# A change to a kernel

A Trainium2 kernel in raw Bass. Each change is traced through the code before it is run; then its result is given, and at the end why.

## The inputs

From the reference program:

~~~python
kernel_name = 'mk_dlrm_tower_d1_rec_r8_325c94'
~~~

The reference program's inputs, by name, type and shape:

~~~text
dense_ctx: float32 [2048, 16]
ids: int32 [2048, 40]
tbl_0: float32 [12500, 64]
tbl_1: float32 [1250, 64]
tbl_2: float32 [1250, 64]
tbl_3: float32 [125000, 64]
tbl_4: float32 [1250, 64]
tbl_5: float32 [12500, 64]
tbl_6: float32 [125000, 64]
tbl_7: float32 [1000, 64]
tbl_8: float32 [1000, 64]
tbl_9: float32 [125000, 64]
tbl_10: float32 [12500, 64]
tbl_11: float32 [1250, 64]
tbl_12: float32 [12500, 64]
tbl_13: float32 [1250, 64]
tbl_14: float32 [1000, 64]
tbl_15: float32 [1250, 64]
tbl_16: float32 [1250, 64]
tbl_17: float32 [1250, 64]
tbl_18: float32 [1250, 64]
tbl_19: float32 [1250, 64]
tbl_20: float32 [1000, 64]
tbl_21: float32 [1000, 64]
tbl_22: float32 [1250, 64]
tbl_23: float32 [1000, 64]
tbl_24: float32 [1250, 64]
tbl_25: float32 [12500, 64]
tbl_26: float32 [12500, 64]
tbl_27: float32 [1250, 64]
tbl_28: float32 [1250, 64]
tbl_29: float32 [12500, 64]
tbl_30: float32 [1250, 64]
tbl_31: float32 [1000, 64]
tbl_32: float32 [1000, 64]
tbl_33: float32 [1000, 64]
tbl_34: float32 [1000, 64]
tbl_35: float32 [1250, 64]
tbl_36: float32 [1250, 64]
tbl_37: float32 [1000, 64]
tbl_38: float32 [1000, 64]
tbl_39: float32 [1250, 64]
W_top1: float32 [796, 512]
b_top1: float32 [512]
W_top2: float32 [512, 256]
b_top2: float32 [256]
W_top3: float32 [256, 1]
L0_rec_W: float32 [780, 64, 64]
~~~

## The kernel

This version passes the check below.

~~~python
import concourse.bass as bass
import concourse.mybir as mybir
import numpy as np
from contextlib import ExitStack
B, F, D, DENSE = 2048, 40, 64, 16
N1, N2 = 512, 256
P128 = 128
GROUPS = 2
GB = B // GROUPS
HALF = 512
CHUNKS = GB // HALF
TILES = GB // P128
PAIRS = F // 2
def block_list():
    out = []
    for k in reversed(range(PAIRS)):
        for i in (2 * k + 1, 2 * k):
            out += [(i, jp) for jp in range(PAIRS - 1, k, -1)]
        out.append((2 * k, k))
    return out
BLOCKS = block_list()
NB = len(BLOCKS)
QUADS = NB // 4
ZQ = 16
ZT = -(-QUADS // ZQ)
DENSE_ROW = 16
W_COLS = 2 * D
LOAD_BLOCKS = 8
FIELDS = F - 1
START = {}
for _n, (_i, _jp) in enumerate(BLOCKS):
    START.setdefault(_i, _n)
COUNT = {i: sum(1 for a, _ in BLOCKS if a == i) for i in START}
def mlp_slot(g, what, k):
    quad = g * QUADS + QUADS - 3 + {"w1": 0, "h1": 1, "h2": 2}[what]
    return 4 * (quad % (P_SLOTS // 4)) + k
def z_place(n, half):
    q, strip = n // 4, n % 4
    return 32 * strip + 2 * (q % ZQ) + half, q // ZQ
U_SLOTS, P_SLOTS, WF_SLOTS, WQ_SLOTS = 3, 12, 2, 3
MLP_STEPS = N1 // P128 + N2 // P128 + 1
RED_LAG = 6
DVE_QUADS = 22
DIRECT = 10
def tr_at(g, r):
    if r < 2:
        return g * NB - 6 + 2 * r
    if g == 0 and r < DIRECT:
        return r * r - r
    return g * NB + max((r - 1) ** 2, r * r - r - 4)
def mlp_at(g, m):
    return g * NB + NB + (-0.55 + 0.001 * m if m < 4 else (0.2, 1.2, 3.2)[m - 4])
def pe_order():
    steps = []
    for g in range(GROUPS):
        for r in range(PAIRS):
            steps.append((tr_at(g, r) - 0.5, ("tr", g, r)))
        for n in range(NB):
            steps.append((g * NB + n, ("main", g, n)))
        for q in range(QUADS):
            at = g * NB + 4 * q + RED_LAG + 0.2
            steps.append((min(at, g * NB + NB - 0.6), ("red", g, q)))
        steps.append((g * NB + NB - 0.601, ("early", g, 0)))
        for m in range(MLP_STEPS):
            steps.append((mlp_at(g, m), ("mlp", g, m)))
    return [s for _, s in sorted(steps, key=lambda x: x[0])]
PE_STEPS = pe_order()
U_USES = [("mlp",) + s[1:] if s[0] == "early" else s for s in PE_STEPS if s[0] != "red" and s[::2] != ("mlp", 0)]
U_AT = {s: k for k, s in enumerate(U_USES)}
def field_seq(g, f):
    return g * FIELDS + (FIELDS - 1 - f)
def hi_key(g, f):
    if f >= FIELDS - 2 and (g or f == FIELDS - 1):
        return g * NB - 0.57 + 0.001 * (FIELDS - 1 - f)
    if g and START[f + 1] == 4:
        return g * NB + 3.45
    return g * NB + START[f + 1] + min(0.5 * COUNT[f + 1], 3.0) + 0.1
def act_order():
    steps = []
    for g in range(GROUPS):
        for r in range(PAIRS):
            steps.append((tr_at(g, r) - 0.4, ("v", g, r)))
        for f in range(FIELDS):
            steps.append((hi_key(g, f), ("hi", g, f)))
        for q in range(QUADS):
            first = g == 0 and q < WQ_SLOTS
            steps.append((-20 + q if first else g * NB + 4 * q - 8, ("wh", g, q)))
        for t in range(ZT):
            q = min(ZQ * (t + 1), QUADS) - 1
            steps.append((min(g * NB + 4 * q + RED_LAG + 0.5, g * NB + NB - 0.58), ("z", g, t)))
        for m in range(MLP_STEPS):
            steps.append((mlp_at(g, m) + (0, 0, 0, 0, 0.3, 2.0, 0.3)[m], ("mlp", g, m)))
    return [s for _, s in sorted(steps, key=lambda x: x[0])]
def dve_order():
    steps = []
    for g in range(GROUPS):
        for n in range(NB):
            steps.append((g * NB + n, ("mul", g, n)))
        for q in range(DVE_QUADS if g == 0 else 0):
            steps.append((-19.5 + q if q < WQ_SLOTS else 4 * q - 7.5, ("wl", g, q)))
        for f in range(FIELDS):
            steps.append((max(hi_key(g, f) + 0.05, g * NB - 0.01) - 0.00001 * f, ("lo", g, f)))
    return [s for _, s in sorted(steps, key=lambda x: x[0])]
def sp_order():
    steps = []
    for g in range(GROUPS):
        for r in range(0 if g else DIRECT, PAIRS):
            before = tr_at(g, r - 1) if r else g * NB - 8
            steps.append((max(before + 0.3, tr_at(g, r) - 8), ("nat", g, r)))
        for f in range(FIELDS):
            if f >= FIELDS - 2:
                at = tr_at(g, PAIRS - 1 - f // 2) + 0.7 - 0.001 * f
            else:
                at = max(hi_key(g, f + 2) + 0.07, g * NB + 0.001, tr_at(g, PAIRS - 1 - f // 2) - 0.3)
            steps.append((at - 0.00001 * f, ("dup", g, f)))
        for c in range(NB // LOAD_BLOCKS):
            at = g * NB + LOAD_BLOCKS * c - 19
            steps.append((min(at, -18) if g == 0 and c < 2 else at, ("w", g, c)))
        steps.append((g * NB + NB - 5.5, ("w1", g, 0)))
    return [s for _, s in sorted(steps, key=lambda x: x[0])]
NEAR, FAR, RAMP, SLOPE = 1.5, 2.5, 8, 0.1
PACE, START_PACE = 3.5, 110
def pool_order():
    total = GROUPS * PAIRS * TILES * 2
    steps, done = [], 0
    for w in range(DVE_QUADS, GROUPS * QUADS):
        g, q = divmod(w, QUADS)
        ahead = min(NEAR + max(0, w - RAMP) * SLOPE, FAR)
        pairs = min(max(4 * q - 7.75, 0.25) ** 0.5 + ahead, PAIRS)
        need = int((g * PAIRS + pairs) * TILES * 2) + 2
        if w >= 30:
            need = max(need, int(PACE * w + START_PACE))
        need = min(need, total)
        steps += [("gather", x) for x in range(done, need)]
        done = max(done, need)
        steps.append(("wl", w))
    return steps
STAGE_TILES = 4
UNIT = STAGE_TILES * 2
def build(nc, ids, tables, dense_t, w_blocks, w1, b1, w2, b2, w3, y):
    fp32, fp32r, i32 = mybir.dt.float32, mybir.dt.float32r, mybir.dt.int32
    ALU = mybir.AluOpType
    ACT = mybir.ActivationFunctionType
    emb = nc.dram_tensor("emb_scratch", [GROUPS, PAIRS, GB, P128], fp32, kind="Internal").ap()
    ctx = ExitStack()
    with ctx:
        def sb(name, shape, dt=fp32):
            return ctx.enter_context(nc.sbuf_tensor(name, shape, dt))
        def sem(name):
            return ctx.enter_context(nc.semaphore(name))
        V = sb("V", [P128, PAIRS, GB])
        dup = sb("dup", [P128, 2, GB])
        hl = sb("hl", [P128, 2, GB], fp32r)
        wf = sb("wf", [P128, WF_SLOTS, LOAD_BLOCKS * W_COLS])
        wh = sb("wh", [P128, WQ_SLOTS, 4 * W_COLS], fp32r)
        wl = sb("wl", [P128, WQ_SLOTS, 4 * W_COLS], fp32r)
        P = sb("P", [P128, P_SLOTS, GB])
        z = sb("z", [P128, ZT, GB])
        w2s = sb("w2s", [P128, N1 // P128, N2])
        w3s = sb("w3s", [P128, N2 // P128])
        b1s = sb("b1s", [P128, N1 // P128])
        b2s = sb("b2s", [P128, N2 // P128])
        stage = sb("stage", [P128, 2, STAGE_TILES, P128])
        nat = sb("nat", [P128, TILES, P128])
        idx = sb("idx", [P128, GROUPS * TILES, F], i32)
        ident = sb("ident", [P128, P128])
        sel = sb("sel", [P128, 62])
        def w1_in(g):
            k = mlp_slot(g, "w1", 0)
            return P[:, k:k + 4, :].rearrange("p s b -> p (s b)")[:, 0:ZT * N1].rearrange("p (t n) -> p t n", t=ZT)
        Ups = ctx.enter_context(nc.psum_tensor("Ups", [P128, U_SLOTS, GB], fp32))
        Zps = ctx.enter_context(nc.psum_tensor("Zps", [P128, GB], fp32))
        consts_loaded = sem("consts_loaded")
        idx_loaded = sem("idx_loaded")
        ident_zeroed = sem("ident_zeroed")
        ident_ready = sem("ident_ready")
        sel_zeroed = sem("sel_zeroed")
        sel_ready = sem("sel_ready")
        gathered = [sem("gathered0"), sem("gathered1")]
        direct_gathered = [sem(f"direct_gathered{n}") for n in range(4)]
        emb_written = [sem("emb_written0"), sem("emb_written1")]
        nat_loaded = sem("nat_loaded")
        dup_loaded = [sem("dup_loaded0"), sem("dup_loaded1")]
        wf_loaded = [sem("wf_loaded0"), sem("wf_loaded1")]
        w1_loaded = sem("w1_loaded")
        dense_loaded = sem("dense_loaded")
        tr_done = sem("tr_done")
        main_done = sem("main_done")
        red_done = sem("red_done")
        mlp_done = sem("mlp_done")
        mul_done = sem("mul_done")
        lo_done = sem("lo_done")
        v_done = sem("v_done")
        hi_done = sem("hi_done")
        wh_done = sem("wh_done")
        z_done = sem("z_done")
        mlp_out = sem("mlp_out")
        wl_done = sem("wl_done")
        y_written = sem("y_written")
        block = ctx.enter_context(nc.Block())
        def wait(eng, s, value):
            if value > 0:
                eng.wait_ge(s, value)
        @block.sync
        def _(sp):
            sp.dma_start(idx[:, :, :], ids).then_inc(idx_loaded, 16)
            for kind, g, x in sp_order():
                if (kind, g, x) == ("w", 0, 5):
                    for dst, src in (
                        (w2s[:, :, :], w2.rearrange("(k p) n -> p k n", p=P128)),
                        (w3s[:, :], w3),
                        (b1s[:, :], b1),
                        (b2s[:, :], b2),
                    ):
                        sp.dma_start(dst, src).then_inc(consts_loaded, 16)
                if kind == "w":
                    c = g * (NB // LOAD_BLOCKS) + x
                    wait(sp, wl_done, 2 * (c - 1))
                    wait(sp, wh_done, 2 * (c - 1))
                    for h in range(2):
                        sp.dma_start(wf[D * h:D * h + D, c % WF_SLOTS, :],
                                     w_blocks[:, x * LOAD_BLOCKS * W_COLS:(x + 1) * LOAD_BLOCKS * W_COLS]
                                     ).then_inc(wf_loaded[c % WF_SLOTS], 16)
                elif kind == "w1":
                    sp.wait_ge(red_done, g * QUADS + QUADS - 2)
                    sp.dma_start(w1_in(g), w1).then_inc(w1_loaded, 16)
                elif kind == "nat":
                    m = g * PAIRS + x
                    wait(sp, tr_done, m)
                    wait(sp, emb_written[0], 16 * (m - DIRECT + 1))
                    wait(sp, emb_written[1], 16 * (m - DIRECT + 1))
                    sp.dma_start(nat[:, :, :], emb[g, x].rearrange("(t p) c -> p t c", p=P128)
                                 ).then_inc(nat_loaded, 16)
                else:
                    s = field_seq(g, x)
                    wait(sp, lo_done, s - 1)
                    wait(sp, v_done, g * PAIRS + PAIRS - x // 2)
                    for h in range(2):
                        sp.dma_start(dup[D * h:D * h + D, s % 2, :],
                                     V[D * (x % 2):D * (x % 2) + D, x // 2, :]).then_inc(dup_loaded[s % 2], 16)
            sp.wait_ge(y_written, 16 * GROUPS)
        @block.gpsimd
        def _(pool):
            pool.memset(ident[:, :], 0.0).then_inc(ident_zeroed, 1)
            pool.wait_ge(ident_zeroed, 1)
            pool.affine_select(out=ident[:, :], in_=ident[:, :], compare_op=ALU.not_equal, fill=1.0, base=0,
                               pattern=[[-1, P128]], channel_multiplier=1).then_inc(ident_ready, 1)
            pool.wait_ge(idx_loaded, 16)
            n_units = GROUPS * PAIRS * 2
            def write_out(u):
                g, rest = divmod(u, PAIRS * 2)
                r, h = divmod(rest, 2)
                pool.wait_ge(gathered[u % 2], 16 * UNIT * (u // 2 - DIRECT + 1))
                rows = slice(h * STAGE_TILES * P128, (h + 1) * STAGE_TILES * P128)
                pool.dma_start(emb[g, r, rows, :].rearrange("(t p) c -> p t c", p=P128), stage[:, u % 2, :, :]
                               ).then_inc(emb_written[u % 2], 16)
            for kind, x in pool_order():
                if kind == "gather":
                    u, k = divmod(x, UNIT)
                    g, rest = divmod(u, PAIRS * 2)
                    r, h = divmod(rest, 2)
                    t, f = k // 2, k % 2
                    direct = g == 0 and r < DIRECT
                    done = direct_gathered[u % 4] if direct else gathered[u % 2]
                    buf = nat[:, h * STAGE_TILES + t, :] if direct and r % 2 else stage[:, u % 2, t, :]
                    if k == 0 and h == 0 and direct and r >= 2:
                        pool.wait_ge(tr_done, r - 1)
                    if k == 0 and h == 0 and g == 0 and r == DIRECT:
                        pool.wait_ge(tr_done, DIRECT - 1)
                    if k == 0 and u >= 2 * DIRECT + 2:
                        pool.wait_ge(emb_written[u % 2], 16 * (u // 2 - DIRECT))
                    field = 2 * (PAIRS - 1 - r) + f
                    tile = g * TILES + h * STAGE_TILES + t
                    pool.indirect_dma_start(
                        out=buf[:, D * f:D * f + D], out_offset=None, in_=tables[field][:, :],
                        in_offset=bass.IndirectOffsetOnAxis(ap=idx[:, tile, field:field + 1], axis=0),
                    ).then_inc(done, 16)
                    if k == 1 and u > 2 * DIRECT:
                        write_out(u - 1)
                    if u == n_units - 1 and k == UNIT - 1:
                        write_out(u)
                else:
                    c = x // 2
                    if x == DVE_QUADS:
                        pool.wait_ge(wl_done, DVE_QUADS)
                    pool.wait_ge(wf_loaded[c % WF_SLOTS], 32 * (c // WF_SLOTS + 1))
                    pool.wait_ge(wh_done, x + 1)
                    wait(pool, main_done, 4 * (x - WQ_SLOTS + 1))
                    half = slice((x % 2) * 4 * W_COLS, (x % 2 + 1) * 4 * W_COLS)
                    pool.tensor_tensor(wl[:, x % WQ_SLOTS, :], wf[:, c % WF_SLOTS, half], wh[:, x % WQ_SLOTS, :],
                                       ALU.subtract).then_inc(wl_done, 1)
        @block.scalar
        def _(act):
            for kind, g, x in act_order():
                if kind == "v":
                    slot = U_AT[("tr", g, x)] % U_SLOTS
                    act.wait_ge(tr_done, g * PAIRS + x + 1)
                    if g:
                        act.wait_ge(mul_done, (g - 1) * NB + NB - PAIRS + x + 1)
                    act.copy(V[:, PAIRS - 1 - x, :], Ups[:, slot, :]).then_inc(v_done, 1)
                elif kind == "hi":
                    s = field_seq(g, x)
                    act.wait_ge(dup_loaded[s % 2], 32 * (s // 2 + 1))
                    if s >= 2:
                        g2, f2 = divmod(s - 2, FIELDS)
                        f2 = FIELDS - 1 - f2
                        act.wait_ge(main_done, g2 * NB + START[f2] + COUNT[f2])
                    act.copy(hl[:, s % 2, :], dup[:, s % 2, :]).then_inc(hi_done, 1)
                elif kind == "wh":
                    w = g * QUADS + x
                    c = w // 2
                    act.wait_ge(wf_loaded[c % WF_SLOTS], 32 * (c // WF_SLOTS + 1))
                    wait(act, main_done, 4 * (w - WQ_SLOTS + 1))
                    wait(act, wl_done, w - WQ_SLOTS + 1)
                    half = slice((w % 2) * 4 * W_COLS, (w % 2 + 1) * 4 * W_COLS)
                    act.copy(wh[:, w % WQ_SLOTS, :], wf[:, c % WF_SLOTS, half]).then_inc(wh_done, 1)
                elif kind == "z":
                    act.wait_ge(red_done, g * QUADS + min(ZQ * (x + 1), QUADS))
                    act.copy(z[:, x, :], Zps[:, :]).then_inc(z_done, 1)
                    if x == ZT - 1:
                        act.wait_ge(z_done, (g + 1) * ZT)
                        act.dma_start(z[DENSE_ROW:DENSE_ROW + DENSE, x, :],
                                      dense_t[:, g * GB:(g + 1) * GB]).then_inc(dense_loaded, 16)
                else:
                    slot = U_AT[("mlp", g, x)] % U_SLOTS
                    if g == 0 and x == 0:
                        act.wait_ge(consts_loaded, 16 * 4)
                    act.wait_ge(mlp_done, g * MLP_STEPS + x + 1)
                    if x < 4:
                        act.activation(P[:, mlp_slot(g, "h1", x), :], Ups[:, slot, :], ACT.Relu, bias=b1s[:, x:x + 1]
                                       ).then_inc(mlp_out, 1)
                    elif x < 6:
                        act.activation(P[:, mlp_slot(g, "h2", x - 4), :], Ups[:, slot, :], ACT.Relu, bias=b2s[:, x - 4:x - 3]
                                       ).then_inc(mlp_out, 1)
                    else:
                        act.copy(P[0:1, mlp_slot(g, "h2", 2), :], Ups[0:1, slot, :]).then_inc(mlp_out, 1)
                        act.wait_ge(mlp_out, (g + 1) * MLP_STEPS)
                        act.dma_start(y[g * GB:(g + 1) * GB, :].rearrange("n o -> o n"), P[0:1, mlp_slot(g, "h2", 2), :]
                                      ).then_inc(y_written, 16)
        @block.vector
        def _(dve):
            dve.memset(sel[:, :], 0.0).then_inc(sel_zeroed, 1)
            dve.wait_ge(sel_zeroed, 1)
            dve.memset(sel[0:D, 30:31], 1.0).then_inc(sel_ready, 1)
            dve.memset(sel[D:P128, 31:32], 1.0).then_inc(sel_ready, 1)
            for kind, g, x in dve_order():
                if kind == "mul":
                    n = g * NB + x
                    slot = U_AT[("main", g, x)] % U_SLOTS
                    dve.wait_ge(main_done, n + 1)
                    dve.wait_ge(v_done, g * PAIRS + PAIRS - BLOCKS[x][1])
                    wait(dve, red_done, (n - P_SLOTS) // 4 + 1)
                    if g and x < P_SLOTS:
                        dve.wait_ge(mlp_done, MLP_STEPS * (g - 1) + (4, 6, 7)[x // 4])
                        if x >= 8:
                            dve.wait_ge(y_written, 16 * g)
                    dve.tensor_tensor(P[:, n % P_SLOTS, :], Ups[:, slot, :], V[:, BLOCKS[x][1], :], ALU.mult
                                      ).then_inc(mul_done, 1)
                elif kind == "wl":
                    c = x // 2
                    dve.wait_ge(wf_loaded[c % WF_SLOTS], 32 * (c // WF_SLOTS + 1))
                    dve.wait_ge(wh_done, x + 1)
                    wait(dve, main_done, 4 * (x - WQ_SLOTS + 1))
                    half = slice((x % 2) * 4 * W_COLS, (x % 2 + 1) * 4 * W_COLS)
                    dve.tensor_tensor(wl[:, x % WQ_SLOTS, :], wf[:, c % WF_SLOTS, half], wh[:, x % WQ_SLOTS, :],
                                      ALU.subtract).then_inc(wl_done, 1)
                else:
                    s = field_seq(g, x)
                    dve.wait_ge(hi_done, s + 1)
                    dve.tensor_tensor(hl[D:P128, s % 2, :], dup[D:P128, s % 2, :], hl[D:P128, s % 2, :], ALU.subtract
                                      ).then_inc(lo_done, 1)
        @block.tensor
        def _(pe):
            pe.wait_ge(ident_ready, 1)
            pe.wait_ge(sel_ready, 2)
            def wait_slot(step):
                k = U_AT[step] - U_SLOTS
                if k < 0:
                    return
                kind, g, x = U_USES[k]
                if kind == "main":
                    pe.wait_ge(mul_done, g * NB + x + 1)
                elif kind == "tr":
                    pe.wait_ge(v_done, g * PAIRS + x + 1)
                else:
                    pe.wait_ge(mlp_out, g * MLP_STEPS + x + 1)
            for step in PE_STEPS:
                kind, g, x = step
                if kind == "early":
                    step = ("mlp", g, 0)
                if kind != "red":
                    if kind == "early" or step[::2] != ("mlp", 0):
                        wait_slot(step)
                    slot = U_AT[step] % U_SLOTS
                if kind == "tr":
                    m = g * PAIRS + x
                    direct = g == 0 and x < DIRECT
                    if not direct:
                        pe.wait_ge(nat_loaded, 16 * (m - DIRECT + 1))
                    for t in range(TILES):
                        rows = nat[:, t, :]
                        if direct and t % STAGE_TILES == 0:
                            pe.wait_ge(direct_gathered[2 * (x % 2) + t // STAGE_TILES], 16 * UNIT * (x // 2 + 1))
                        if direct and x % 2 == 0:
                            rows = stage[:, t // STAGE_TILES, t % STAGE_TILES, :]
                        last = pe.transpose(Ups[:, slot, P128 * t:P128 * (t + 1)], rows, ident[:, :])
                    last.then_inc(tr_done, 1)
                elif kind == "main":
                    i = BLOCKS[x][0]
                    w, s = g * QUADS + x // 4, field_seq(g, i)
                    pe.wait_ge(wh_done, w + 1)
                    pe.wait_ge(wl_done, w + 1)
                    pe.wait_ge(lo_done, s + 1)
                    cols = slice((x % 4) * W_COLS, (x % 4 + 1) * W_COLS)
                    for c in range(CHUNKS):
                        out = Ups[:, slot, HALF * c:HALF * (c + 1)]
                        v = hl[:, s % 2, HALF * c:HALF * (c + 1)]
                        pe.matmul(out, wh[:, w % WQ_SLOTS, cols], v, start=True, stop=False)
                        last = pe.matmul(out, wl[:, w % WQ_SLOTS, cols], v, start=False, stop=True)
                    last.then_inc(main_done, 1)
                elif kind == "red":
                    q = x % ZQ
                    pe.wait_ge(mul_done, g * NB + 4 * x + 4)
                    if q == 0:
                        wait(pe, z_done, g * ZT + x // ZQ)
                    for c in range(CHUNKS):
                        for strip in range(4):
                            n = g * NB + 4 * x + strip
                            last = pe.matmul(Zps[32 * strip:32 * strip + 32, HALF * c:HALF * (c + 1)],
                                             sel[:, 30 - 2 * q:62 - 2 * q],
                                             P[:, n % P_SLOTS, HALF * c:HALF * (c + 1)],
                                             start=q == 0, stop=q == ZQ - 1 or x == QUADS - 1)
                    last.then_inc(red_done, 1)
                elif kind == "early" or x < 4:
                    if kind == "early":
                        pe.wait_ge(consts_loaded, 16 * 4)
                        pe.wait_ge(w1_loaded, 16 * (g + 1))
                        pe.wait_ge(z_done, g * ZT + ZT - 1)
                    parts = [(c, k) for c in range(CHUNKS) for k in range(ZT)]
                    if kind == "early":
                        parts = parts[:ZT - 1]
                    elif x == 0:
                        parts = parts[ZT:-1] + [(0, ZT - 1), (1, ZT - 1)]
                    for c, k in parts:
                        if x == 0 and (c, k) == (0, ZT - 1):
                            pe.wait_ge(z_done, g * ZT + ZT)
                            pe.wait_ge(dense_loaded, 16 * (g + 1))
                        last = pe.matmul(Ups[:, slot, HALF * c:HALF * (c + 1)],
                                         w1_in(g)[:, k, P128 * x:P128 * (x + 1)], z[:, k, HALF * c:HALF * (c + 1)],
                                         start=k == 0, stop=k == ZT - 1)
                    if kind == "mlp":
                        last.then_inc(mlp_done, 1)
                elif x < 6:
                    m = x - 4
                    for c in range(CHUNKS):
                        for k in range(4):
                            if x == 4 and c == 0:
                                pe.wait_ge(mlp_out, g * MLP_STEPS + k + 1)
                            last = pe.matmul(Ups[:, slot, HALF * c:HALF * (c + 1)],
                                             w2s[:, k, P128 * m:P128 * (m + 1)],
                                             P[:, mlp_slot(g, "h1", k), HALF * c:HALF * (c + 1)],
                                             start=k == 0, stop=k == 3)
                    last.then_inc(mlp_done, 1)
                else:
                    for c in range(CHUNKS):
                        for k in range(2):
                            if c == 0:
                                pe.wait_ge(mlp_out, g * MLP_STEPS + 5 + k)
                            last = pe.matmul(Ups[0:1, slot, HALF * c:HALF * (c + 1)], w3s[:, k:k + 1],
                                             P[:, mlp_slot(g, "h2", k), HALF * c:HALF * (c + 1)], start=k == 0, stop=k == 1)
                    last.then_inc(mlp_done, 1)
def kernel(**inputs):
    import concourse.bacc as bacc
    from concourse.bass_utils import run_bass_kernel_spmd
    W = np.asarray(inputs["L0_rec_W"])
    first = {}
    for i in range(F):
        first[i] = sum(F - 1 - a for a in range(i))
    wb = np.zeros((D, NB, 2, D), W.dtype)
    for n, (i, jp) in enumerate(BLOCKS):
        for half in range(2):
            j = 2 * jp + half
            if j > i:
                wb[:, n, half, :] = W[first[i] + j - i - 1]
    W1 = np.asarray(inputs["W_top1"])
    w1 = np.zeros((P128, ZT, N1), W1.dtype)
    for n, (i, jp) in enumerate(BLOCKS):
        for half in range(2):
            j = 2 * jp + half
            if j > i:
                row, tile = z_place(n, half)
                w1[row, tile] = W1[first[i] + j - i - 1]
    pairs = F * (F - 1) // 2
    w1[DENSE_ROW:DENSE_ROW + DENSE, ZT - 1] = W1[pairs:]
    arrays = {
        "ids": np.ascontiguousarray(np.asarray(inputs["ids"]).reshape(B // P128, P128, F).transpose(1, 0, 2)),
        "dense_t": np.ascontiguousarray(np.asarray(inputs["dense_ctx"]).T),
        "w_blocks": wb.reshape(D, NB * W_COLS),
        "w1": w1,
        "b1": np.ascontiguousarray(np.asarray(inputs["b_top1"]).reshape(-1, P128).T),
        "w2": np.ascontiguousarray(inputs["W_top2"]),
        "b2": np.ascontiguousarray(np.asarray(inputs["b_top2"]).reshape(-1, P128).T),
        "w3": np.ascontiguousarray(np.asarray(inputs["W_top3"]).reshape(-1, P128).T),
    }
    for f in range(F):
        arrays[f"tbl_{f}"] = np.ascontiguousarray(inputs[f"tbl_{f}"])
    nc = bacc.Bacc("TRN2", target_bir_lowering=False, num_devices=1)
    t = {k: nc.dram_tensor(k, a.shape, mybir.dt.from_np(a.dtype), kind="ExternalInput").ap()
         for k, a in arrays.items()}
    y = nc.dram_tensor("y", [B, 1], mybir.dt.float32, kind="ExternalOutput").ap()
    build(nc, t["ids"], [t[f"tbl_{f}"] for f in range(F)], t["dense_t"], t["w_blocks"], t["w1"], t["b1"],
          t["w2"], t["b2"], t["w3"], y)
    r = run_bass_kernel_spmd(nc, [arrays], core_ids=[0])
    return r.results[0]["y"]
~~~

## The check

Each version is built for the chip and then run in the instruction-level simulator with its race detector on. The run must end, and the outputs must be finite and agree with the reference within bounds. A version can fail by a data race, a semaphore race, a deadlock, NaN or inf, wrong values, a read of memory that it has not written, or a refusal by the build. The simulator fills memory that was never written with NaN and refuses most reads of bytes that still belong to an earlier tile.

## Change 1, to the kernel above

~~~diff
--- before.py
+++ after.py
@@ -69,19 +69,22 @@
 U_AT = {s: k for k, s in enumerate(U_USES)}
 def field_seq(g, f):
     return g * FIELDS + (FIELDS - 1 - f)
-def hi_key(g, f):
-    if f >= FIELDS - 2 and (g or f == FIELDS - 1):
-        return g * NB - 0.57 + 0.001 * (FIELDS - 1 - f)
-    if g and START[f + 1] == 4:
-        return g * NB + 3.45
-    return g * NB + START[f + 1] + min(0.5 * COUNT[f + 1], 3.0) + 0.1
+def split_at(g, jp):
+    ready = tr_at(g, PAIRS - 1 - jp) + 0.05
+    if jp == PAIRS - 1:
+        return max(ready, g * NB - 0.57)
+    return max(ready, copy_at(g, 2 * jp + 2) + 0.1)
+def copy_at(g, f):
+    if f == FIELDS - 1:
+        return max(tr_at(g, 0), g * NB - 0.57) + 0.2
+    return max(g * NB + START[f + 1] + 0.1, split_at(g, f // 2) + 0.1)
 def act_order():
     steps = []
     for g in range(GROUPS):
         for r in range(PAIRS):
             steps.append((tr_at(g, r) - 0.4, ("v", g, r)))
-        for f in range(FIELDS):
-            steps.append((hi_key(g, f), ("hi", g, f)))
+        for jp in range(PAIRS):
+            steps.append((split_at(g, jp), ("hi", g, jp)))
         for q in range(QUADS):
             first = g == 0 and q < WQ_SLOTS
             steps.append((-20 + q if first else g * NB + 4 * q - 8, ("wh", g, q)))
@@ -98,8 +101,8 @@
             steps.append((g * NB + n, ("mul", g, n)))
         for q in range(DVE_QUADS if g == 0 else 0):
             steps.append((-19.5 + q if q < WQ_SLOTS else 4 * q - 7.5, ("wl", g, q)))
-        for f in range(FIELDS):
-            steps.append((max(hi_key(g, f) + 0.05, g * NB - 0.01) - 0.00001 * f, ("lo", g, f)))
+        for jp in range(PAIRS):
+            steps.append((max(split_at(g, jp) + 0.05, g * NB - 0.01) - 0.00001 * jp, ("lo", g, jp)))
     return [s for _, s in sorted(steps, key=lambda x: x[0])]
 def sp_order():
     steps = []
@@ -108,11 +111,7 @@
             before = tr_at(g, r - 1) if r else g * NB - 8
             steps.append((max(before + 0.3, tr_at(g, r) - 8), ("nat", g, r)))
         for f in range(FIELDS):
-            if f >= FIELDS - 2:
-                at = tr_at(g, PAIRS - 1 - f // 2) + 0.7 - 0.001 * f
-            else:
-                at = max(hi_key(g, f + 2) + 0.07, g * NB + 0.001, tr_at(g, PAIRS - 1 - f // 2) - 0.3)
-            steps.append((at - 0.00001 * f, ("dup", g, f)))
+            steps.append((copy_at(g, f), ("copy", g, f)))
         for c in range(NB // LOAD_BLOCKS):
             at = g * NB + LOAD_BLOCKS * c - 19
             steps.append((min(at, -18) if g == 0 and c < 2 else at, ("w", g, c)))
@@ -149,7 +148,8 @@
         def sem(name):
             return ctx.enter_context(nc.semaphore(name))
         V = sb("V", [P128, PAIRS, GB])
-        dup = sb("dup", [P128, 2, GB])
+        vh = sb("vh", [P128, GB], fp32r)
+        vl = sb("vl", [P128, GB], fp32r)
         hl = sb("hl", [P128, 2, GB], fp32r)
         wf = sb("wf", [P128, WF_SLOTS, LOAD_BLOCKS * W_COLS])
         wh = sb("wh", [P128, WQ_SLOTS, 4 * W_COLS], fp32r)
@@ -180,7 +180,7 @@
         direct_gathered = [sem(f"direct_gathered{n}") for n in range(4)]
         emb_written = [sem("emb_written0"), sem("emb_written1")]
         nat_loaded = sem("nat_loaded")
-        dup_loaded = [sem("dup_loaded0"), sem("dup_loaded1")]
+        hl_loaded = [sem("hl_loaded0"), sem("hl_loaded1")]
         wf_loaded = [sem("wf_loaded0"), sem("wf_loaded1")]
         w1_loaded = sem("w1_loaded")
         dense_loaded = sem("dense_loaded")
@@ -233,11 +233,14 @@
                                  ).then_inc(nat_loaded, 16)
                 else:
                     s = field_seq(g, x)
-                    wait(sp, lo_done, s - 1)
-                    wait(sp, v_done, g * PAIRS + PAIRS - x // 2)
-                    for h in range(2):
-                        sp.dma_start(dup[D * h:D * h + D, s % 2, :],
-                                     V[D * (x % 2):D * (x % 2) + D, x // 2, :]).then_inc(dup_loaded[s % 2], 16)
+                    if s >= 2:
+                        g2, f2 = divmod(s - 2, FIELDS)
+                        f2 = FIELDS - 1 - f2
+                        sp.wait_ge(main_done, g2 * NB + START[f2] + COUNT[f2])
+                    sp.wait_ge(lo_done, g * PAIRS + PAIRS - x // 2)
+                    rows = slice(D * (x % 2), D * (x % 2) + D)
+                    sp.dma_start(hl[0:D, s % 2, :].bitcast(fp32), vh[rows, :].bitcast(fp32)).then_inc(hl_loaded[s % 2], 16)
+                    sp.dma_start(hl[D:P128, s % 2, :].bitcast(fp32), vl[rows, :].bitcast(fp32)).then_inc(hl_loaded[s % 2], 16)
             sp.wait_ge(y_written, 16 * GROUPS)
         @block.gpsimd
         def _(pool):
@@ -299,13 +302,13 @@
                         act.wait_ge(mul_done, (g - 1) * NB + NB - PAIRS + x + 1)
                     act.copy(V[:, PAIRS - 1 - x, :], Ups[:, slot, :]).then_inc(v_done, 1)
                 elif kind == "hi":
-                    s = field_seq(g, x)
-                    act.wait_ge(dup_loaded[s % 2], 32 * (s // 2 + 1))
-                    if s >= 2:
-                        g2, f2 = divmod(s - 2, FIELDS)
-                        f2 = FIELDS - 1 - f2
-                        act.wait_ge(main_done, g2 * NB + START[f2] + COUNT[f2])
-                    act.copy(hl[:, s % 2, :], dup[:, s % 2, :]).then_inc(hi_done, 1)
+                    act.wait_ge(v_done, g * PAIRS + PAIRS - x)
+                    if g or x < PAIRS - 1:
+                        s = field_seq(g, 2 * x + 1 if x < PAIRS - 1 else 2 * x) - 1
+                        act.wait_ge(hl_loaded[s % 2], 32 * (s // 2 + 1))
+                        if s:
+                            act.wait_ge(hl_loaded[(s - 1) % 2], 32 * ((s - 1) // 2 + 1))
+                    act.copy(vh[:, :], V[:, x, :]).then_inc(hi_done, 1)
                 elif kind == "wh":
                     w = g * QUADS + x
                     c = w // 2
@@ -365,10 +368,8 @@
                     dve.tensor_tensor(wl[:, x % WQ_SLOTS, :], wf[:, c % WF_SLOTS, half], wh[:, x % WQ_SLOTS, :],
                                       ALU.subtract).then_inc(wl_done, 1)
                 else:
-                    s = field_seq(g, x)
-                    dve.wait_ge(hi_done, s + 1)
-                    dve.tensor_tensor(hl[D:P128, s % 2, :], dup[D:P128, s % 2, :], hl[D:P128, s % 2, :], ALU.subtract
-                                      ).then_inc(lo_done, 1)
+                    dve.wait_ge(hi_done, g * PAIRS + PAIRS - x)
+                    dve.tensor_tensor(vl[:, :], V[:, x, :], vh[:, :], ALU.subtract).then_inc(lo_done, 1)
         @block.tensor
         def _(pe):
             pe.wait_ge(ident_ready, 1)
@@ -410,7 +411,7 @@
                     w, s = g * QUADS + x // 4, field_seq(g, i)
                     pe.wait_ge(wh_done, w + 1)
                     pe.wait_ge(wl_done, w + 1)
-                    pe.wait_ge(lo_done, s + 1)
+                    pe.wait_ge(hl_loaded[s % 2], 32 * (s // 2 + 1))
                     cols = slice((x % 4) * W_COLS, (x % 4 + 1) * W_COLS)
                     for c in range(CHUNKS):
                         out = Ups[:, slot, HALF * c:HALF * (c + 1)]
~~~

### Trace

1. The diff, in order.
   - `hi_key` is removed; `split_at` and `copy_at` are added.
   - `act_order` issues `hi` per pair (20 per group, was 39 per field).
   - `dve_order` issues `lo` per pair.
   - `sp_order` replaces `dup` with `copy`, still per field.
   - `dup` (8 KiB per partition) becomes `vh` and `vl` (4 KiB each, fp32r).
   - `dup_loaded` becomes `hl_loaded`.
   - SP copies `vh` and `vl` rows into `hl` by DMA, after waits on `main_done` and `lo_done`.
   - ACT writes `vh` after `v_done` and `hl_loaded`. DVE writes `vl`.
   - PE's main waits on `hl_loaded` instead of `lo_done`.

2. Constants. The block count is the sum of 2(19-k)+1 over k, so NB = 400, QUADS = 100, FIELDS = 39, ZT = 7. With r = 19-jp: START[2jp+1] = r², COUNT = r; START[2jp] = r²+r, COUNT = r+1. SBUF space is unchanged: 8192 bytes leave, 4096+4096 enter.

3. Values. `hl[0:D]` receives the `vh` rows of field x and `hl[D:P128]` the `vl` rows, with `rows` starting at D*(x%2). The old code put rounded V below and V minus rounded V above, for the same field. The stationary operand is unchanged. All 1024 columns of both halves are written before PE reads, so nothing unwritten is read.

4. First keys, g=0. hi19 is at -0.57, copy38 at -0.37, hi18 at -0.27, copy37 at 0.1, copy36 at 1.1, hi17 at 2.05, copy35 at 2.15, copy34 at 4.1, hi16 at 6.05, copy33 at 6.15. DVE has lo19 at -0.01019 and lo18 at -0.01018, both before mul 0. The order is descending jp, as the counts need.

5. Can `vh` be overwritten while a copy still reads it? For x=18, g=0: `s = field_seq(g, 2 * x + 1 ...) - 1` = 0, so ACT waits for `hl_loaded[0]` at 32, which is field 38, the only field of pair 19. For x=17: s=2 and s-1=1, fields 36 and 37, waiting 64 on index 0 and 32 on index 1. For g=1, x=19: s=38 and 37, fields 0 and 1 of group 0. For g=1, x=18: s=39 (field 38) and 38. Each covers every copy of the preceding pair.

6. Does DVE's read of the old `vh` precede the new ACT write? The copies waited `lo_done, g * PAIRS + PAIRS - x // 2`, so `hl_loaded` carries it. The `vl` overwrite follows `hi_done` of the new pair, which followed both copies; the read sides are covered.

7. Is `hl` overwritten too early? copy s waits `main_done` through field s-2. For s=2 that is START[38]+COUNT = 1; for s=39 it is field 1, 361+19 = 380; for s=40 it is field 0, 400. PE's `hl_loaded[s % 2], 32 * (s // 2 + 1)` protects the read: s=39 wants 640, exactly 20 odd copies.

8. Semaphore sharing. The Trainium skill's DMA page warns that two DMAs in flight on one semaphore may fill a partial count. Here the pair for s both go on index s%2, and every waiter wants both, a full 32. Could s+2 start before waiters on s pass? PE's waits on s all precede the `main_done` count that s+2 needs. ACT's waits in hi(x) are on fields 2x+3 and 2x+2; the later users of those indices, fields 2x+1 and 2x, wait for lo of pair x, which follows hi(x). At the group edge, s=39 and s=40 wait for `lo_done` 21 and 22, after hi19 and hi18. No mixed count can satisfy a wait.

9. V across groups. ACT's v(1,x) waits `mul_done` 381+x. Those mains use field 0, whose `hl` copy waited `lo_done` 20, so all DVE reads of V in group 0 are complete. ACT's own hi reads precede those lo instructions by `hi_done`. The removed SP reads of V take their `v_done` wait with them; the new readers have ACT's `v_done` wait and `hi_done`.

10. Deadlock, g=0 middle. For r=10 (jp=9): tr at 86, hi at 86.05, lo at 86.10, copy19 at 90.1 waiting main 90, needed by main 100. hi9 waits for copy20, key 81.1, which waits main 81. Load c=13 at key 85 wants `wh_done` and `wl_done` 24, whose instructions want main 84; field 21 was loaded at 72.15. nat10 at 78 wants pair 10 written: before w=22 Pool gathers 185 tiles, past the write of unit 21. nat11 at 98 wants unit 23 written; 195 gathers are issued before w=25, after wl 24, which wants main 88. These all point backwards.

11. Deadlock at the group edge. Keys: hi19 399.43, copy38 399.63, hi18 399.73, copy37 400.1, copy36 401.1, hi17 401.2, copy35 402.1, copy34 404.1, hi16 404.2. ACT runs z6 at 399.42, hi19, mlp0-3 at 399.45 to 399.453, then hi18. DVE runs mul 399, lo19, lo18, mul 400. hi18 waits for copy38, which waits for lo19, which waits for hi19 only. PE's mlp0-3 precede main 400 and need no new item. SP's earlier w1 (394.5) needs red 97, placed at 394.2, and nat(1,2) (396.3) needs tr(1,1) at 395.5. No cycle.

12. Onwards: lo17 at 401.25 is behind mul 401, whose field 37 waits main 400 and lo18. hi17 waits copy36 (main 401). hi16 waits copy34 (main 404), so mains 400-403, behind nothing of hi16. PE's mlp6 at 403.2 reuses mlp5's slot; ACT reaches mlp5 at 403.2 after hi17. mul 408 wants `y_written`, issued by ACT at 403.5. hi15 at 409.2 waits copy32 (main 409), and lo15 comes after mul 409, whose field 33 was copied at 406.1. Later r follow the same spacing.

13. Legality. `tensor_tensor(vl, V, vh)` is SBUF only and starts at partition 0 on all sides. The DMA moves rows between partition halves through dim 0. The skill says a float32r destination always casts and a cast is SWDGE only; both sides carry `.bitcast(fp32)`, so SP has a plain copy. One question stays: whether the build demands that an fp32r matmul operand be written by an fp32r-output instruction, since `hl` is now written only under fp32. The bytes were rounded in `vh` and `vl`. The Trainium skill does not say such a rule exists, so no failure follows from printed lines.

14. Weighing. Ordering, counts and queue orders all close. The riskiest new access is ACT's rewrite of the single `vh` while SP copies read it, closed by the two `act.wait_ge(hl_loaded[...])` lines. The remaining doubt is the build's view of the bitcast DMA. The forecast is a pass.

Verdict before the run: it passes the check (chance of passing: 72 in 100).

### Result

The version passed the check. It also gave the right result on a Trainium2 chip.

## Why change 1 passed

A near version deadlocked:

~~~text
DeadlockException: Deadlock detected!
simulate(): machine quiescent with 17 timeline(s) still parked — deadlock:
  Core 0: DVE waits for ACT, ACT waits for SP, SP waits for DVE.
  Core 0: DVE is stuck at I-4850 (TensorTensor, kernel.py:372): hi_done (Sem128) is 1 and must be >= 2. ACT I-3732 (TensorCopy, kernel.py:311) would add 1, but ACT is stuck at it; 38 more instructions would add to it.
  Core 0: ACT is stuck at I-3732 (TensorCopy, kernel.py:311): hl_loaded0 (Sem115) is 0 and must be >= 32. SP I-62 (DMACopy, kernel.py:242) would add 16, but SP is stuck at it; 77 m
~~~

From that version to this one:

~~~diff
--- before.py
+++ after.py
@@ -103,5 +103,5 @@
             steps.append((-19.5 + q if q < WQ_SLOTS else 4 * q - 7.5, ("wl", g, q)))
         for jp in range(PAIRS):
-            steps.append((max(split_at(g, jp) + 0.05, g * NB - 0.01), ("lo", g, jp)))
+            steps.append((max(split_at(g, jp) + 0.05, g * NB - 0.01) - 0.00001 * jp, ("lo", g, jp)))
     return [s for _, s in sorted(steps, key=lambda x: x[0])]
 def sp_order():
~~~

The easiest place to break is the DVE order of the first two `lo` steps. `split_at(0, 19)` is -0.57 and `split_at(0, 18)` is -0.27. After adding 0.05, `max(..., g * NB - 0.01)` lifts both to -0.01. The loop appends ascending `jp` and Python's sort keeps ties in that order, so without a tie-break pair 18 comes before pair 19. The term `- 0.00001 * jp` makes the keys -0.01018 and -0.01019, so pair 19 goes first. In group 1 both keys would be 399.99; the term separates them likewise.

The near version lacks only that term, and its message shows the cycle. DVE sits at `TensorTensor` with `hi_done` 1 and 2 needed, which is the `lo` of pair 18. ACT's `TensorCopy` for pair 18 needs `hl_loaded0` at 32. SP's copy of field 38 would supply it, but waits for `lo_done` 1, which is meant for pair 19's `lo` but which the stuck DVE instruction would be the first to add; pair 19's `lo` is queued behind it.

The rule comes from code and message: a single `vh` and `vl` need descending pairs in all three orders. The old kernel also subtracted 0.00001 * f. The rewrite of `vh` is held by ACT's two `hl_loaded` waits, and that of `vl` by `hi_done` behind them.

The trace in hindsight. The forecast was right. Step 4 decided it: it computed "lo19 at -0.01019 and lo18 at -0.01018" and noted that the counts need descending pairs; step 11 repeated the order at the group edge. Step 14 named the `vh` rewrite as riskiest, while the near run shows the key tie to be the closer danger. One sentence of step 9 is too wide: at `mul_done` 381+x the `lo` reads of V in group 0 are complete, and so are the `mul` reads of the slot that v(1,x) overwrites, but later `mul` steps of group 0 may still have to read other slots of V; the conclusion that the overwrite is safe stands. Step 13 left open whether the build accepts `hl` written through `.bitcast(fp32)` and read by fp32r matmuls; the build and the chip result settle that for this code. Step 12's "Later r follow the same spacing" was extrapolated, not traced; the passing run shows no deadlock there.

To carry over. When per-item steps become steps over a single shared buffer and are ordered by computed sort keys, compute the first keys of each group after any `max` clamp, and check that ties still fall in the order the cumulative semaphore counts require on every engine.
